# Hop bias moved from an augmented TensorE product to a float32 VectorE add, with the set-up, semaphore counts and PSUM hand-over reworked around it

A Trainium2 kernel in raw Bass, reviewed for correctness before it was run.

## The reference

~~~python
import numpy as np
import jax
import jax.numpy as jnp
def _softmax(x, axis=-1):
    return jax.nn.softmax(x, axis=axis)
def _gelu(x):
    return jax.nn.gelu(x, approximate=True)
def _silu(x):
    return jax.nn.silu(x)
def _sigmoid(x):
    return jax.nn.sigmoid(x)
def _layernorm(x, axis=-1, eps=1e-05):
    m = jnp.mean(x, axis=axis, keepdims=True)
    v = jnp.var(x, axis=axis, keepdims=True)
    return (x - m) / jnp.sqrt(v + eps)
def _scatter_add(tgt, idx, src, axis=0):
    return tgt.at[idx].add(src)
def _segment_sum(src, seg, n):
    return jax.ops.segment_sum(src, seg, n)
kernel_name = 'mk_adj_ffn_d1_adj_r2_02df37'
def setup_inputs(seed: int=0):
    np.random.seed(seed)
    _w = jnp.asarray
    def _rec_inputs():
        import jax
        import jax.numpy as jnp
        _gk = jax.random.key(seed)
        x = -0.0002928 + 1 * jax.random.normal(jax.random.fold_in(_gk, 1), (128, 128, 256), jnp.float32)
        _a = jax.random.bernoulli(jax.random.fold_in(_gk, 2), 0.03125, (128, 128, 128))
        _a = jnp.logical_or(_a, jnp.swapaxes(_a, -1, -2))
        _a = jnp.logical_or(_a, jnp.eye(128, dtype=bool))
        _af = _a.astype(jnp.float32)
        _af = _af * jax.random.uniform(jax.random.fold_in(_gk, 3), (128, 128, 128), jnp.float32, 0.05, 1)
        adj = _af
        return (x, adj)
    x, adj = _rec_inputs()
    def _L0_gnn_setup():
        import jax, jax.numpy as jnp
        import numpy as np
        B, N, DIN, DOUT, K = (4, 1024, 256, 256, 3)
        key = jax.random.key(seed)
        ks = jax.random.split(key, 8)
        X = jax.random.normal(ks[0], (B, N, DIN), dtype=jnp.float32)
        A = jax.random.uniform(ks[1], (B, N, N), dtype=jnp.float32)
        Wv = jax.random.normal(ks[2], (DIN, DOUT), dtype=jnp.float32) * 0.02
        bv = jax.random.normal(ks[3], (DOUT,), dtype=jnp.float32) * 0.02
        aw = jax.random.normal(ks[4], (2 * DOUT, 1), dtype=jnp.float32) * 0.05
        ab = jax.random.normal(ks[5], (1,), dtype=jnp.float32) * 0.05
        Wk = jax.random.normal(ks[6], (K, DIN, DOUT), dtype=jnp.float32) * 0.02
        bk = jax.random.normal(ks[7], (K, DOUT), dtype=jnp.float32) * 0.02
        return {'X': X, 'A': A, 'Wv': Wv, 'bv': bv, 'aw': aw, 'ab': ab, 'Wk': Wk, 'bk': bk}
    _L0_gnn_all = _L0_gnn_setup()
    _L0_gnn_in = {k: v for k, v in _L0_gnn_all.items() if k in ('Wv', 'bv', 'aw', 'ab', 'Wk', 'bk')}
    del _L0_gnn_all
    def _L0_ffn_setup():
        import jax, jax.numpy as jnp
        import numpy as np
        CAPACITY_FACTOR = 1.2
        key = jax.random.key(seed)
        k1, k2, k3 = jax.random.split(key, 3)
        B, S, D, E = (8, 2048, 256, 16)
        x = jax.random.normal(k1, (B, S, D), dtype=jnp.float32)
        switch_w = jax.random.normal(k2, (E, D), dtype=jnp.float32) * 0.02
        switch_b = jnp.zeros((E,), dtype=jnp.float32)
        expert_w = jax.random.normal(k3, (E, D, D), dtype=jnp.float32) * 0.02
        expert_b = jnp.zeros((E, D), dtype=jnp.float32)
        return {'x': x, 'switch_w': switch_w, 'switch_b': switch_b, 'expert_w': expert_w, 'expert_b': expert_b}
    _L0_ffn_all = _L0_ffn_setup()
    _L0_ffn_in = {k: v for k, v in _L0_ffn_all.items() if k in ('switch_w', 'switch_b', 'expert_w', 'expert_b')}
    del _L0_ffn_all
    return {'x': x, 'adj': adj, 'L0_gnn_Wv': _L0_gnn_in['Wv'], 'L0_gnn_bv': _L0_gnn_in['bv'], 'L0_gnn_aw': _L0_gnn_in['aw'], 'L0_gnn_ab': _L0_gnn_in['ab'], 'L0_gnn_Wk': _L0_gnn_in['Wk'], 'L0_gnn_bk': _L0_gnn_in['bk'], 'L0_ffn_switch_w': _L0_ffn_in['switch_w'], 'L0_ffn_switch_b': _L0_ffn_in['switch_b'], 'L0_ffn_expert_w': _L0_ffn_in['expert_w'], 'L0_ffn_expert_b': _L0_ffn_in['expert_b']}
def reference(x, adj, L0_gnn_Wv, L0_gnn_bv, L0_gnn_aw, L0_gnn_ab, L0_gnn_Wk, L0_gnn_bk, L0_ffn_switch_w, L0_ffn_switch_b, L0_ffn_expert_w, L0_ffn_expert_b):
    import jax
    import jax.numpy as jnp
    def _L0_gnn_ref(X, A, Wv, bv, aw, ab, Wk, bk):
        import jax, jax.numpy as jnp
        import numpy as np
        B, N, DIN, DOUT, K = (4, 1024, 256, 256, 3)
        d = Wv.shape[1]
        Xw = X @ Wv + bv
        sj = Xw @ aw[:d, 0]
        si = Xw @ aw[d:, 0]
        e = jax.nn.leaky_relu(sj[:, None, :] + si[:, :, None] + ab[0], negative_slope=0.2)
        alpha_matrix = A * jnp.exp(e)
        transition = alpha_matrix / (jnp.sum(alpha_matrix, axis=-1, keepdims=True) + 1e-12)
        H = jnp.zeros(X.shape[:-1] + (d,), dtype=X.dtype)
        Xk = X
        for k in range(Wk.shape[0]):
            H = H + Xk @ Wk[k] + bk[k]
            Xk = jnp.einsum('bij,bjd->bid', transition, Xk)
        return jax.nn.relu(H)
    def _L0_ffn_ref(x, switch_w, switch_b, expert_w, expert_b):
        import jax, jax.numpy as jnp
        import numpy as np
        CAPACITY_FACTOR = 1.2
        B, S, D = x.shape
        E = switch_w.shape[0]
        N = B * S
        xf = x.reshape(N, D)
        logits = xf @ switch_w.T + switch_b
        probs = jax.nn.softmax(logits, axis=-1)
        route_probs = jnp.max(probs, axis=-1)
        routes = jnp.argmax(probs, axis=-1)
        oh = jax.nn.one_hot(routes, E, dtype=jnp.int32)
        pos = jnp.take_along_axis(jnp.cumsum(oh, axis=0), routes[:, None], axis=1)[:, 0] - 1
        capacity = int(CAPACITY_FACTOR * N / E)
        keep = pos < capacity
        buf = jnp.zeros((E, capacity, D), dtype=xf.dtype).at[routes, pos].set(xf)
        y = jnp.einsum('ecd,efd->ecf', buf, expert_w) + expert_b[:, None, :]
        gathered = y[routes, jnp.minimum(pos, capacity - 1)]
        out = jnp.where(keep[:, None], gathered, xf) * route_probs[:, None]
        return out.reshape(B, S, D)
    x = x + _L0_gnn_ref(_layernorm(x, axis=-1), adj, L0_gnn_Wv, L0_gnn_bv, L0_gnn_aw, L0_gnn_ab, L0_gnn_Wk, L0_gnn_bk)
    x = x + _L0_ffn_ref(_layernorm(x, axis=-1), L0_ffn_switch_w, L0_ffn_switch_b, L0_ffn_expert_w, L0_ffn_expert_b)
    return x
_drawn_inputs = setup_inputs
def setup_inputs(seed=0):
    import zlib
    import numpy as np
    out = dict(_drawn_inputs(seed))
    spreads = {'L0_ffn_switch_b': (0.0, 0.1), 'L0_ffn_expert_b': (0.0, 0.772)}
    factors = {'L0_gnn_Wv': 3.259, 'L0_gnn_bv': 8.0, 'L0_gnn_aw': 3.327}
    for name, (base, spread) in spreads.items():
        noise = np.random.default_rng([zlib.crc32(name.encode()), seed]).standard_normal(out[name].shape)
        drawn = base * np.exp(spread * noise) if base else spread * noise
        out[name] = jnp.asarray(drawn.astype(out[name].dtype))
    for name, factor in factors.items():
        out[name] = (out[name] * factor).astype(out[name].dtype)
    return out
~~~

## The kernel before

This version passed the check below.

Parts that the change does not touch are left out, as marked.

~~~python
from contextlib import ExitStack
import concourse.bass as bass
from concourse import mybir
P = 128
ALU = mybir.AluOpType
ACT = mybir.ActivationFunctionType
F32 = mybir.dt.float32
F32R = mybir.dt.float32r
BF16 = mybir.dt.bfloat16
U32 = mybir.dt.uint32
I32 = mybir.dt.int32
AX_X = mybir.AxisListType.X
EPS = 1e-5
ROW_EPS = 1e-12
SLOPE = 0.2
CAPACITY_FACTOR = 1.2
BODY = 16
G = 4
FILL_AT = 1
NOWHERE = 1.0e6
LAG_X1 = 2
LAG_XFT = 3
LAG_ROUTE = 7
LAG_OUT = 10
LEAD_STATS = 7
LEAD_X0 = 2
LEAD_XT = 1
FIRST_STEP = 4
LAG_TILE = 16
REST = 2
def graph_then_experts(nc, x, adj, WvT, bv, aw, ab, Wk, bk, swT, sb_, ewT, eb, out):
    B, N, D = x.shape
    KT = D // P
    E = swT.shape[1]
    TOK = B * N
    CAP = int(CAPACITY_FACTOR * TOK / E)
    TILES = P * E
    TOP = E * CAP + E - 1
    ROWS = E * (P + CAP)
    TILE_U = E * P
    ROW = D + 4
    NMR, RSTD, PROB, TOKEN = D, D + 1, D + 2, D + 3
    NV = 4
    W0C = D + NV
    PASSES = B // BODY
    RB, RI, RY = 4, 8, 8
    EPP = 2
    NB = BODY // G
    NG = B // G
    WOVEN = B + 1 - FIRST_STEP * G - LAG_TILE
    STEPPED = (NG - FIRST_STEP) * G
    LASTS = 2 * E - 1
    NT = STEPPED + LASTS
    assert N == P and Wk.shape[0] == 3 and B % BODY == 0 and G == 4
    rowbuf = nc.dram_tensor("rowbuf", [ROWS, ROW], F32, kind="Internal").ap()
    parts = nc.dram_tensor("parts", [2, E, D], F32R, kind="Internal").ap()
    with ExitStack() as ctx:
        def sb(name, shape, dt=F32):
            return ctx.enter_context(nc.sbuf_tensor(name, shape, dt))
        def psum(name):
            return ctx.enter_context(nc.psum_tensor(name, [P, 512], F32))
        def sem(name):
            return ctx.enter_context(nc.semaphore(name))
# ... lines 64 to 88 left out
        cjs = sb("cjs", [P, 2])
        w12r = lent[:, 0:4, :].rearrange("p (t k) d -> p t (k d)", t=KT)
        w12h = sb("w12h", [P, KT, 2 * D], F32R)
        w12l = sb("w12l", [P, KT, 2 * D], F32R)
        lent_w = sb("lent_w", [P, KT * W0C])
        w0r = lent_w[:].rearrange("p (t d) -> p t d", t=KT)
        w0h = sb("w0h", [P, KT, W0C], F32R)
        w0l = sb("w0l", [P, KT, W0C], F32R)
        lent_b = sb("lent_b", [P, 3 * D])
        bkr = lent_b[0:2, :].rearrange("p (k d) -> p k d", k=3)
        bks = sb("bks", [2, 2, D])
        bkh = sb("bkh", [P, D], F32R)
        bkl = sb("bkl", [2, D], F32R)
        ebr = sb("ebr", [E, D])
        ebh = sb("ebh", [E, D], F32R)
        ebl = sb("ebl", [E, D], F32R)
        ebp = sb("ebp", [P, E * D], F32R)
        ewr = sb("ewr", [P, EPP, KT, D])
        ewh = sb("ewh", [P, E, KT, D], F32R)
        ewl = sb("ewl", [P, E, KT, D], F32R)
        xin = sb("xin", [P, BODY, D])
        ain = sb("ain", [P, BODY, N])
        rows = sb("rows", [P, BODY, ROW])
        rin = sb("rin", [P, RI, ROW])
        od = sb("od", [P, 2 * G, D])
# ... lines 114 to 173 left out
        kept = sb("kept", [P, E + 1])
        fall = sb("fall", [P, E])
        base = sb("base", [P, LASTS])
        stop = sb("stop", [P, LASTS])
        over = sb("over", [P, LASTS])
        mask = sb("mask", [P, LASTS])
        p16 = sb("p16", [P, 1])
        d_v = sem("d_v")
        d_w = sem("d_w")
        d_bkh = sem("d_bkh")
        d_eb = sem("d_eb")
        d_ebp = sem("d_ebp")
        s_eb = sem("s_eb")
        s_ebz = sem("s_ebz")
        d_ew = [sem(f"d_ew{q}") for q in range(EPP)]
        d_x = [sem(f"d_x{q}") for q in range(NB)]
        d_a = [sem(f"d_a{q}") for q in range(NB)]
        d_fill = sem("d_fill")
        d_scat = [sem(f"d_scat{q}") for q in range(NB)]
# ... lines 193 to 279 left out
        def step_of(i):
            return min(i // G, STEPPED // G) + 1
        def woven(it, k):
            i = it * BODY + k - FIRST_STEP * G - LAG_TILE
            return i if 0 <= i < WOVEN else None
# ... lines 285 to 291 left out
        EW = KT * D
# ... lines 293 to 300 left out
        def _(sp):
# ... lines 302 to 304 left out
            def load(c, q):
                sp.dma_start(xin[:, q * G:(q + 1) * G, :], xd[c]).then_inc(d_x[q], 16)
                sp.dma_start(ain[:, q * G:(q + 1) * G, :], ad[c]).then_inc(d_a[q], 16)
            def load_expert(e):
                if e >= EPP:
                    sp.wait_ge(s_ewl, (e - EPP + 1) * KT)
                sp.dma_start(ewr[:, e % EPP], ewT[e].rearrange("(t p) f -> p t f", p=P)).then_inc(d_ew[e % EPP], 16)
            sp.dma_start(xin[:, 0:G, :], xd[0]).then_inc(d_x[0], 16)
            sp.dma_start(wvt, WvT.rearrange("(t p) d -> p t d", p=P)).then_inc(d_v, 16)
            sp.dma_start(awt[:], aw.rearrange("p (h t) -> p h t", h=2)).then_inc(d_v, 16)
            sp.dma_start(bvt[:], bv).then_inc(d_v, 16)
            sp.dma_start(abt[:], ab.rearrange("(a o) -> a o", a=1).to_broadcast([P, 1])).then_inc(d_v, 16)
            for r in range(2):
                sp.dma_start(bkr[r:r + 1, :, :], bk.rearrange("(a k) d -> a k d", a=1)).then_inc(d_w, 16)
            for kt in range(KT):
                ks = slice(kt * P, (kt + 1) * P)
                sp.dma_start(w12r[:, kt, 0:D], Wk[2, ks, :]).then_inc(d_w, 16)
                sp.dma_start(w12r[:, kt, D:2 * D], Wk[1, ks, :]).then_inc(d_w, 16)
                sp.dma_start(w0r[:, kt, 0:D], Wk[0, ks, :]).then_inc(d_w, 16)
            sp.dma_start(xin[:, G:2 * G, :], xd[1]).then_inc(d_x[1], 16)
            sp.dma_start(ain[:, 0:G, :], ad[0]).then_inc(d_a[0], 16)
            sp.dma_start(swb[:], sb_.rearrange("(a o) -> a o", a=1).to_broadcast([P, E])).then_inc(d_w, 16)
            sp.dma_start(sw[:], swT.rearrange("(t p) e -> p t e", p=P)).then_inc(d_w, 16)
            sp.dma_start(ain[:, G:2 * G, :], ad[1]).then_inc(d_a[1], 16)
            sp.dma_start(ebr[:], eb).then_inc(d_eb, 16)
            sp.wait_ge(s_vc, KT + 4)
            sp.dma_start(bkh[1:2, :].bitcast(F32), bkl[0:1, :].bitcast(F32)).then_inc(d_bkh, 16)
            load(2, 2)
            load_expert(0)
            for q in range(3, NB):
                load(q, q)
            load_expert(1)
            sp.wait_ge(s_eb, 2)
            sp.dma_start(parts[0].bitcast(F32), ebh[:].bitcast(F32)).then_inc(d_ebp, 16)
            sp.dma_start(parts[1].bitcast(F32), ebl[:].bitcast(F32)).then_inc(d_ebp, 16)
            sp.wait_ge(d_ebp, 32)
# ... lines 341 to 359 left out
            for c in range(NG + 3):
# ... lines 361 to 366 left out
                if c + NB < NG:
                    sp.wait_ge(s_x1, (c + 1) * G)
                    load(c + NB, c % NB)
                if 2 * c + 4 < E:
# ... lines 371 to 381 left out
        def _(pool):
            pool.memset(fill, 0.0).then_inc(s_pc, 1)
            pool.wait_ge(s_pc, 1)
            pool.memset(rin[:, RI - 1, TOKEN:ROW], NOWHERE).then_inc(s_fill, 1)
            pool.memset(onesf[:], 1.0).then_inc(s_pc, 1)
            pool.memset(steps_bf[:], float(E)).then_inc(s_pc, 1)
            pool.memset(mhalf[:], -0.5).then_inc(s_pc, 1)
            pool.memset(cvec[:], 0.0).then_inc(s_pc, 1)
            pool.memset(w0r[:, :, D:W0C], 0.0).then_inc(s_pc, 1)
            pool.memset(two_ones[:].bitcast(F32), 0.0).then_inc(s_pc, 1)
            pool.memset(bkh[:].bitcast(F32), 0.0).then_inc(s_pc, 1)
            pool.wait_ge(s_pc, 8)
            pool.memset(two_ones[0:2, :].bitcast(F32), 1.0).then_inc(s_pc, 1)
            pool.affine_select(ident[:], onesf[:], pattern=[[1, P]], compare_op=ALU.is_equal, fill=0.0,
                               base=0, channel_multiplier=-1).then_inc(s_pc, 1)
            pool.affine_select(before_bf[:], steps_bf[:], pattern=[[1, P]], compare_op=ALU.is_gt, fill=0.0,
                               base=0, channel_multiplier=-1).then_inc(s_pc, 1)
            pool.iota(rev[:], pattern=[[0, G], [-1, E]], base=E, channel_multiplier=0,
                      allow_small_or_imprecise_dtypes=True).then_inc(s_pc, 1)
            pool.iota(pos[:, 1, G * E:(G + 1) * E], pattern=[[1, E]], base=0, channel_multiplier=0,
                      allow_small_or_imprecise_dtypes=True).then_inc(s_pc, 1)
            pool.iota(rows[:, 0:G, TOKEN], pattern=[[P, G]], base=0, channel_multiplier=1,
                      allow_small_or_imprecise_dtypes=True).then_inc(s_tok, 1)
            def slot_fn(it, k):
                g = k + LEAD_X0
                if valid(it, g):
# ... lines 408 to 414 left out
                    pool.tensor_scalar(x0[:, g % 2, :], xin[:, g % BODY, :], nm1[:, q, g % G:g % G + 1],
                                       r1[:, q, g % G:g % G + 1], ALU.add, ALU.mult).then_inc(s_x0, 1)
                i = woven(it, k - 1)
                if i is not None:
# ... lines 419 to 426 left out
                if valid(it, g):
# ... lines 428 to 433 left out
                    if g % G == 0:
                        pool.wait_ge(s_slot, bat(it, g) + 1)
                        if not (isinstance(it, int) and it == 0 and g == 0):
# ... lines 437 to 439 left out
                            pool.tensor_scalar(rows[:, r:r + G, TOKEN], rows[:, rp:rp + G, TOKEN],
                                               float(G * P), None, ALU.add).then_inc(s_tok, 1)
                        pool.wait_ge(s_tok, bat(it, g) + 1)
                        alone(pool)
# ... lines 444 to 464 left out
            pool.iota(done[:], pattern=[[1, E]], base=0, channel_multiplier=0,
                      allow_small_or_imprecise_dtypes=True).then_inc(s_tk, 1)
            pool.iota(most[:], pattern=[[1, E]], base=E * CAP, channel_multiplier=0,
                      allow_small_or_imprecise_dtypes=True).then_inc(s_tk, 1)
            pool.iota(nth[:], pattern=[[TILE_U, LASTS]], base=0, channel_multiplier=0,
                      allow_small_or_imprecise_dtypes=True).then_inc(s_tk, 1)
            pool.iota(p16[:], pattern=[[0, 1]], base=0, channel_multiplier=E,
                      allow_small_or_imprecise_dtypes=True).then_inc(s_tk, 1)
            pool.memset(ones_e[:], 1.0).then_inc(s_tk, 1)
            pool.memset(full[:], 0).then_inc(s_tk, 1)
            pool.memset(start[:], 0.0).then_inc(s_tk, 1)
            pool.memset(kept[:], 0.0).then_inc(s_tk, 1)
            pool.memset(step_u[:], 0.0).then_inc(s_tk, 1)
            pool.wait_ge(s_tk, 9)
            pool.iota(step_u[:, :, E - 1], pattern=[[TILE_U, LASTS]], base=TILE_U, channel_multiplier=0,
                      allow_small_or_imprecise_dtypes=True).then_inc(s_tk, 1)
            last_row = pool.to_reg(ROWS - 1)
            top_row = pool.to_reg(TOK - 1)
            pool.memset(ebp[:].bitcast(F32), 0.0).then_inc(s_ebz, 1)
            pool.wait_ge(s_pc, 13)
            phase_a(pool, slot_fn, -LEAD_X0, LAG_OUT)
            for i in range(WOVEN + LAG_OUT - REST - 2, NT):
                scatter(i)
        @block.scalar
        def _(act):
            act.wait_ge(s_fill, 1)
            act.wait_ge(d_w, 16 * (3 * KT + 4))
            act.copy(w12h[:], w12r).then_inc(s_wh, 1)
            def slot_fn(it, k):
                g = k + LEAD_XT
                gx = k - LAG_XFT
                if it == 0 and k == FILL_AT:
                    act.dma_start(rowbuf[0:E * P].rearrange("(p o) r -> p o r", o=E),
                                  fill.rearrange("p (o r) -> p o r", o=1).to_broadcast([P, E, ROW])).then_inc(d_fill, 16)
                if valid(it, g):
                    act.wait_ge(s_x0t, it * BODY + g + 1)
# ... lines 501 to 505 left out
                if valid(it, g):
                    act.wait_ge(s_tt, it * BODY + g + 1)
                    act.copy(tt[:, g % 2, :], ps_t[:, P:2 * P]).then_inc(s_tte, 1)
                go = k - LAG_OUT
                if valid(it, go):
# ... lines 511 to 515 left out
                    act.activation(od[:, b2 * G + j, :], rows[:, go % BODY, 0:D], ACT.Identity,
                                   bias=oc[:, b2, j:j + 1], scale=oa[:, b2, j:j + 1]).then_inc(s_odw, 1)
                if valid(it, g):
                    act.wait_ge(s_tz2, it * BODY + g + 1)
                    act.copy(z1[:, g % 2, :], ps_z12[g % 2][:, D:2 * D]).then_inc(s_z1, 1)
                i = woven(it, k)
                if i is not None:
# ... lines 523 to 533 left out
                if g % G == 0 and valid(it, g):
                    q = g // G % 2
                    act.wait_ge(s_mv2, it * BODY + g + G)
                    act.mul(nm2[:, q, :], mv2[:, q * G:(q + 1) * G, 0], -1.0)
                    act.add(ve2[:, q, :], mv2[:, q * G:(q + 1) * G, 1], EPS).then_inc(s_ve2, 1)
                g = k + LEAD_STATS - G
                if g % G == 0 and valid(it, g):
                    q = g // G % 2
                    act.wait_ge(s_mv1, it * BODY + g + G)
                    act.mul(nm1[:, q, :], mv1[:, q * G:(q + 1) * G, 0], -1.0)
                    act.add(ve1[:, q, :], mv1[:, q * G:(q + 1) * G, 1], EPS).then_inc(s_ve1, 1)
                g = k - LAG_ROUTE
                if g % G == 0 and valid(it, g):
# ... lines 547 to 582 left out
                tile(i)
        @block.vector
        def _(dve):
            vc = [0]
            def link(ins):
                vc[0] += 1
                ins.then_inc(s_vc, 1)
                dve.wait_ge(s_vc, vc[0])
            def set_up():
                dve.wait_ge(d_w, 16 * (3 * KT + 4))
                link(dve.tensor_tensor(bks[:, 0, :], bkr[:, 0, :], bkr[:, 1, :], ALU.add))
                link(dve.tensor_tensor(bks[:, 1, :], bks[:, 0, :], bkr[:, 2, :], ALU.add))
                link(dve.tensor_copy(bkh[0:2, :], bks[:, 1, :]))
                link(dve.tensor_tensor(bkl[:], bks[:, 1, :], bkh[0:2, :].bitcast(F32), ALU.subtract))
                dve.wait_ge(s_wh, 1)
                link(dve.tensor_tensor(w12l[:], w12r, w12h[:].bitcast(F32), ALU.subtract))
                dve.wait_ge(s_pe0, 1)
                for kt in range(KT):
                    dve.tensor_copy(w0r[:, kt, D:D + 2], ps_set[:, 2 * kt:2 * kt + 2])
                link(dve.tensor_copy(cjs[:], ps_set[:, 2 * KT:2 * KT + 2]))
                link(dve.tensor_scalar(w0r[:, :, D + 2], w0r[:, :, D + 1], SLOPE, None, ALU.mult))
                link(dve.tensor_copy(w0h[:], w0r))
                link(dve.tensor_tensor(w0l[:], w0r, w0h[:].bitcast(F32), ALU.subtract))
                link(dve.tensor_tensor(csum[:, 0:1], cjs[:, 0:1], cjs[:, 1:2], ALU.add))
                link(dve.tensor_tensor(cvec[:, 1:2], csum[:, 0:1], abt[:], ALU.add))
                link(dve.tensor_scalar(cvec[:, 2:3], cvec[:, 1:2], SLOPE, None, ALU.mult))
            def expert_biases(it, k):
# ... lines 610 to 612 left out
                if isinstance(it, int) and it == 0 and k == 1:
                    dve.wait_ge(s_eb, 1)
                    dve.tensor_tensor(ebl[:], ebr[:], ebh[:].bitcast(F32), ALU.subtract).then_inc(s_eb, 1)
            def slot_fn(it, k):
                def n(rel):
# ... lines 618 to 622 left out
                names, advances = step(LAG_ROUTE + 5), step(LAG_ROUTE + 6)
                gr = k - LAG_ROUTE
                gp = gr - 1
                routes = gr % G == 0 and valid(it, gr)
                places = gp % G == 0 and valid(it, gp)
                gf = gp - 1
                completes = gf % G == 0 and valid(it, gf)
                g = k - LAG_X1
                if valid(it, g):
                    r = g % BODY
                    dve.wait_ge(s_tz1, n(g))
                    if g % G == 0:
                        ge(dve, d_scat[r // G], it * 16 * G + 16 * G * (g // BODY))
                        ge(dve, s_odw, it * BODY + g - BODY + G)
                    dve.scalar_tensor_tensor(rows[:, r, 0:D], ps_z0[g % 2][:, 0:D], 0.0, xin[:, r, :],
                                             ALU.max, ALU.add).then_inc(s_x1, 1)
                i = woven(it, k - 1)
                if i is not None:
                    finish(i)
                if routes:
                    scaled_logits(it, gr)
                if places:
                    sum_probs(it, gp)
                if completes:
                    norm_field(it, gf)
                g = k + LEAD_XT
                if valid(it, g):
                    dve.wait_ge(s_x0h, n(g))
                    if valid(it, k - LAG_XFT):
                        dve.wait_ge(s_xfe, n(k - LAG_XFT))
                    dve.tensor_tensor(xtl[:, g % 2, :], ps_xt[:, 0:D], xth[:, g % 2, :].bitcast(F32),
                                      ALU.subtract).then_inc(s_x0l, 1)
                if counts is not None:
                    backlog(counts)
# ... lines 657 to 671 left out
                if valid(it, g):
                    dve.wait_ge(s_x1, n(g))
                    dve.bn_stats(st2[:, g % 2, :], rows[:, g % BODY, 0:D]).then_inc(s_st2, 1)
                if routes:
                    top_logit(it, gr)
# ... lines 677 to 679 left out
                if valid(it, g):
                    dve.wait_ge(s_z0, n(g))
                    dve.tensor_tensor(svs[:, g % 2, :], ps_z0[g % 2][:, D:W0C], cvec[:], ALU.add).then_inc(s_sv, 1)
                if counts is not None:
                    running(counts)
# ... lines 685 to 712 left out
                if valid(it, g):
                    if g % G == 0:
                        dve.wait_ge(d_x[g % BODY // G], 16 * it + 16 * (g // BODY) + 16)
                    dve.bn_stats(st1[:, g % 2, :], xin[:, g % BODY, :]).then_inc(s_st1, 1)
                if counts is not None:
                    rises(counts)
# ... lines 719 to 722 left out
                if m is not None:
                    dve.wait_ge(s_ewh, m + 1)
                    dve.tensor_tensor(piece(ewl_f, m), staged(m), piece(ewh_f, m).bitcast(F32),
                                      ALU.subtract).then_inc(s_ewl, 1)
                if counts is not None:
                    steps(counts)
# ... lines 729 to 732 left out
                if valid(it, g):
                    dve.wait_ge(s_e, n(g))
                    dve.tensor_tensor(em[:, c, :], e1[:, c, :], e2[:, c, :], ALU.max).then_inc(s_em, 1)
                if routes:
                    one_hot(it, gr)
                if places:
                    positions(it, gp)
                if valid(it, g):
# ... lines 741 to 743 left out
                    dve.tensor_tensor_reduce(al[:, c, :], ain[:, g % BODY, :], em[:, c, :], 1.0, ROW_EPS,
                                             ALU.mult, ALU.add, rs[:, c:c + 1]).then_inc(s_al, 1)
                if places:
                    own_positions(it, gp)
# ... lines 748 to 767 left out
            NRO = 11
# ... lines 769 to 772 left out
            def centred():
                dve.wait_ge(s_sws, 1)
                dve.scalar_tensor_tensor(
                    swc[:], ps_log[:, 2 * G * E:2 * G * E + E].rearrange("p (o e) -> p o e", o=1)
                    .to_broadcast([P, KT, E]), -1.0 / D, sw[:], ALU.mult, ALU.add).then_inc(s_swc, 1)
            def scaled_logits(it, g):
                b = bat(it, g)
# ... lines 780 to 782 left out
                dve.tensor_tensor(lg[:], per_expert(ps_log[:, g // G % 2 * G * E:(g // G % 2 + 1) * G * E]),
                                  over_experts(rows[:, r:r + G, RSTD]), ALU.mult).then_inc(s_lgr, 1)
            def add_bias(it, g):
                b = bat(it, g)
                dve.wait_ge(s_lgr, b + 1)
                dve.tensor_tensor(lg[:], lg[:], swb[:].rearrange("p (o e) -> p o e", o=1).to_broadcast([P, G, E]),
                                  ALU.add).then_inc(s_lgb, 1)
            def top_logit(it, g):
                dve.wait_ge(s_lgb, bat(it, g) + 1)
                dve.tensor_reduce(mx[:], lg[:], AX_X, ALU.max).then_inc(s_ro, 1)
            def differences(it, g):
                dve.wait_ge(s_ro, bat(it, g) * NRO + 1)
                dve.tensor_tensor(df[:], lg[:], over_experts(mx[:]), ALU.subtract).then_inc(s_df, 1)
            def candidates(it, g):
                dve.wait_ge(s_df, bat(it, g) + 1)
                dve.scalar_tensor_tensor(wr[:], df[:], 0.0, rev[:], ALU.is_equal, ALU.mult).then_inc(s_ro, 1)
            def first_candidate(it, g):
                dve.wait_ge(s_ro, bat(it, g) * NRO + 2)
                dve.tensor_reduce(mr[:], wr[:], AX_X, ALU.max).then_inc(s_ro, 1)
            def one_hot(it, g):
                dve.wait_ge(s_ro, bat(it, g) * NRO + 3)
                dve.tensor_tensor(oh[:, g // G % 2], rev[:], over_experts(mr[:]), ALU.is_equal).then_inc(s_oh, 1)
            def sum_probs(it, g):
                dve.wait_ge(s_ex, bat(it, g) + 1)
                dve.tensor_reduce(sx[:], ex[:], AX_X, ALU.add).then_inc(s_ro, 1)
            def probability(it, g):
                r = g % BODY
                dve.wait_ge(s_ro, bat(it, g) * NRO + 4)
                dve.reciprocal(rows[:, r:r + G, PROB], sx[:]).then_inc(s_ro, 1)
            def positions(it, g):
                b2 = g // G % 2
# ... lines 814 to 816 left out
                dve.tensor_tensor(
                    per_expert(pos[:, b2, :]), per_expert(ps_t[:, 2 * P:2 * P + (G + 1) * E]),
                    pos[:, 1 - b2, G * E:(G + 1) * E].rearrange("p (o e) -> p o e", o=1)
                    .to_broadcast([P, G + 1, E]), ALU.add).then_inc(s_pos, 1)
            def own_positions(it, g):
                b2 = g // G % 2
# ... lines 823 to 825 left out
            def own_rows(it, g):
                dve.wait_ge(s_ro, bat(it, g) * NRO + 6)
                dve.tensor_reduce(slot[:], sel[:], AX_X, ALU.add).then_inc(s_ro, 1)
            def fields(it, g):
                r = g % BODY
# ... lines 831 to 847 left out
            def row_of_token(it, g):
                b, b2, r, f = fields(it, g)
                ge(dve, d_scat[(r // G - 2) % NB], it * 16 * G + 16 * G * ((g // G - 2) // NB + 1))
                dve.scalar_tensor_tensor(idx[:, b2 * G:(b2 + 1) * G], far[:], float(E * P), slot[:], ALU.add,
                                         ALU.add).then_inc(s_slot, 1)
            NPK = 12
            def by_tile(v, n):
# ... lines 855 to 861 left out
            def backlog(c):
# ... lines 863 to 867 left out
                dve.scalar_tensor_tensor(left[:], count_of(c), float(TOP), done[:], ALU.min,
                                         ALU.subtract).then_inc(s_pick, 1)
            def whole_tiles(c):
                after(c, 1)
                dve.tensor_scalar(full[:, 1:1 + E], left[:], -TILE_U, None, ALU.bitwise_and).then_inc(s_pick, 1)
            def running(c):
                after(c, 2)
                dve.tensor_tensor_scan(upto[:], ones_e[:], full[:], 0.0, ALU.mult, ALU.add).then_inc(s_pick, 1)
            def starts(c):
                after(c, 3)
                dve.tensor_tensor(start[:, 0:E], done[:], upto[:, 0:E], ALU.subtract).then_inc(s_pick, 1)
            def passed(c):
                dve.tensor_tensor(past[:, 0:G, :], by_expert(upto[:, 1:1 + E], G), by_tile(nth[:, 0:G], G),
                                  ALU.is_gt).then_inc(s_pick, 1)
            def rises(c):
                after(c, 4)
                dve.tensor_tensor(rise[:], start[:, 0:E], start[:, 1:1 + E], ALU.subtract).then_inc(s_pick, 1)
            def steps(c):
                after(c, 6)
                dve.tensor_tensor(pick[:, 0:G, :], step_u[:, 0:G, :], by_expert(rise[:], G),
                                  ALU.add).then_inc(s_pick, 1)
            def picked(c):
                after(c, 7)
                dve.tensor_tensor(pick[:, 0:G, :], pick[:, 0:G, :], past[:, 0:G, :], ALU.mult).then_inc(s_pick, 1)
            def tile_rows(c):
                after(c, 8)
                i = (c - FIRST_STEP) * G
                with nc.allow_low_precision(reason="whole numbers, summed in float32 and below 2**24"):
                    dve.tensor_reduce(tab_row[:, i:i + G], pick[:, 0:G, :], AX_X, ALU.add).then_inc(s_pick, 1)
            def tile_experts(c):
                after(c, 9)
# ... lines 899 to 901 left out
            def reached(c):
                dve.scalar_tensor_tensor(want[:], start[:, 0:E], float(G * TILE_U), done[:], ALU.add,
                                         ALU.max).then_inc(s_pick, 1)
            def limits(c):
                dve.tensor_tensor(have[:], full[:, 1:1 + E], done[:], ALU.add).then_inc(s_pick, 1)
            def advanced(c):
                after(c, 11)
# ... lines 909 to 949 left out
            def low(i):
                dve.wait_ge(b_hi, i + 1)
                src = ps_tile if i < WOVEN else ps_bx[i % 3]
                dve.tensor_tensor(xtl[:, xr(i), :], src[:, 0:D], xth[:, xr(i), :].bitcast(F32),
                                  ALU.subtract).then_inc(b_lo, 1)
            def finish(i):
                c, r = i % RY, i % RI
                src = ps_tile[:, D:2 * D] if i < WOVEN else ps_by[i % 2][:, 0:D]
# ... lines 958 to 961 left out
                else:
                    dve.tensor_tensor(tok[:, c:c + 1], rin[:, r, TOKEN:ROW], mask[:, i - STEPPED:i - STEPPED + 1],
                                      ALU.max)
                dve.scalar_tensor_tensor(yo[:, c, :], src, rin[:, r, PROB:PROB + 1],
                                         rin[:, r, 0:D], ALU.mult, ALU.add).then_inc(b_fin, 1)
            def tile(i):
                if i + 2 < NT:
                    low(i + 2)
                finish(i)
            dve.wait_ge(s_pc, 13)
            dve.wait_ge(d_v, 16 * 4)
            for t in range(KT):
                link(dve.tensor_scalar(bvb[:, t, :], onesf[:], bvt[:, t:t + 1], None, ALU.mult))
            for k in range(-LEAD_STATS, -LEAD_STATS + G + 1):
                slot_fn(0, k)
            set_up()
            phase_a(dve, slot_fn, -LEAD_STATS + G + 1, LAG_OUT)
            for i in range(WOVEN + LAG_OUT - REST - 1, NT):
                tile(i)
        @block.tensor
        def _(pe):
            pe.wait_ge(d_v, 16 * 4)
            pe.wait_ge(s_vc, KT)
            for kt in range(KT):
                for t in range(KT):
                    pe.matmul(ps_set[:, 2 * kt:2 * kt + 2], wvt[:, t, kt * P:(kt + 1) * P], awt[:, :, t],
                              start=(t == 0), stop=(t == KT - 1))
            for t in range(KT):
                mm = pe.matmul(ps_set[:, 2 * KT:2 * KT + 2], bvb[:, t, :], awt[:, :, t],
                               start=(t == 0), stop=(t == KT - 1))
            mm.then_inc(s_pe0, 1)
            def product(psum_out, part, lhs_h, lhs_l, rhs_h, rhs_l, start=False, stop=False):
                return pe.matmul(psum_out, lhs_l if part == 2 else lhs_h, rhs_l if part == 1 else rhs_h,
                                 start=start, stop=stop, skip_group_check=True)
            PARTS = [(part, t) for part in range(3) for t in range(KT)]
            def slot_fn(it, k):
# ... lines 998 to 1012 left out
                if valid(it, gx):
                    pe.wait_ge(s_x1, n(gx))
                    for t in range(KT):
                        mm = pe.transpose(ps_xt[:, D + t * P:D + (t + 1) * P], rows[:, gx % BODY, t * P:(t + 1) * P],
                                          ident[:])
                    mm.then_inc(s_xft, 1)
                if valid(it, g):
                    pe.wait_ge(s_x0, n(g))
                    for t in range(KT):
                        mm = pe.transpose(ps_xt[:, t * P:(t + 1) * P], x0[:, g % 2, t * P:(t + 1) * P], ident[:])
                    mm.then_inc(s_x0t, 1)
                if valid(it, k):
                    if isinstance(it, int) and it * BODY + k == 0:
                        pe.wait_ge(d_w, 16 * (3 * KT + 4))
                        pe.wait_ge(s_vc, KT + 12)
                    if valid(it, k - 2):
                        pe.wait_ge(s_z1, n(k - 2))
                    times_w(ps_z12[c][:], w12h, w12l, PARTS[:3], False)
                g = k - 1
                d = g % 2
                if valid(it, g):
                    pe.wait_ge(s_tm, n(g))
                    gr = k - LAG_ROUTE - 2
                    if gr % G == 0 and valid(it, gr):
                        pe.wait_ge(s_pos, bat(it, gr) + 1)
                    pe.transpose(ps_t[:, P:2 * P], tm[:, d, :], ident[:]).then_inc(s_tt, 1)
                if valid(it, k):
                    if valid(it, k - 2):
                        pe.wait_ge(s_x1, n(k - 2))
                    times_w(ps_z0[c][:, 0:W0C], w0h, w0l, PARTS, True).then_inc(s_z0, 1)
                if valid(it, g):
                    pe.wait_ge(s_tte, n(g))
                    pe.wait_ge(s_z2, n(g))
                    pe.matmul(ps_z12[d][:, D:2 * D], tt[:, d, :], z2[:, d, :], start=False, stop=True,
                              skip_group_check=True).then_inc(s_tz2, 1)
                i = woven(it, k)
                if i is not None:
                    turn(i)
                gr = k - LAG_ROUTE - 1
                if gr % G == 0 and valid(it, gr):
# ... lines 1053 to 1060 left out
                    pe.matmul(ps_t[:, o:o + G * E], before_bf[:], ohf, start=False, stop=True,
                              skip_group_check=True).then_inc(s_pre, 1)
                if valid(it, k):
                    times_w(ps_z12[c][:], w12h, w12l, PARTS[3:4], False)
                    pe.wait_ge(s_sv, n(k))
                    pe.transpose(ps_t[:, 0:P], svs[:, c, 0:1].to_broadcast([P, P]), ident[:]).then_inc(s_st, 1)
                    times_w(ps_z12[c][:], w12h, w12l, PARTS[4:], True).then_inc(s_z12, 1)
                if valid(it, gx):
                    j = gx % G
# ... lines 1070 to 1073 left out
                    if j == 0:
                        ge(pe, s_lgr, bat(it, gx))
                    for t in range(KT):
                        mm = pe.matmul(ps_log[:, (b2 * G + j) * E:(b2 * G + j + 1) * E], xft[:, t * P:(t + 1) * P], swc[:, t, :],
                                       start=(t == 0), stop=(t == KT - 1), skip_group_check=True)
                    if j == G - 1:
                        mm.then_inc(s_log, 1)
                if valid(it, g):
                    pe.wait_ge(s_z1, n(g))
                    pe.matmul(ps_z0[d][:, 0:D], tt[:, d, :], z1[:, d, :], start=False, stop=False,
                              skip_group_check=True)
                    if isinstance(it, int) and it * BODY + g == 0:
                        pe.wait_ge(d_bkh, 16)
                    pe.matmul(ps_z0[d][:, 0:D], two_ones[:], bkh[:], start=False, stop=True,
                              skip_group_check=True).then_inc(s_tz1, 1)
                if it * BODY + k == 1:
                    for t in range(KT):
                        mm = pe.matmul(ps_log[:, 2 * G * E:2 * G * E + E], onesf[:], sw[:, t, :],
                                       start=(t == 0), stop=(t == KT - 1))
                    mm.then_inc(s_sws, 1)
                i = woven(it, k)
                if i is not None:
                    expert(i)
                if it * BODY + k == B + REST:
                    for i in range(2):
                        turn(WOVEN + i)
                i = tailed(it, k)
                if i is not None:
                    tile(i)
            def turn(i):
# ... lines 1104 to 1111 left out
                dst = ps_tile if i < WOVEN else ps_bx[i % 3]
                for t in range(KT):
                    mm = pe.transpose(dst[:, t * P:(t + 1) * P], x0[:, xr(i), t * P:(t + 1) * P], ident[:])
                mm.then_inc(b_xt, 1)
            def expert(i):
                if i == 0:
                    pe.wait_ge(d_ebp, 48)
                    pe.wait_ge(s_ewl, E * KT)
                if i == WOVEN:
                    pe.wait_ge(s_x1, B)
                if i >= WOVEN + 2:
                    pe.wait_ge(b_fin, i - 1)
                pe.wait_ge(s_tab, step_of(i))
                e = pe.value_load(tab_exp[0:1, i:i + 1], min_val=0, max_val=E - 1)
                pe.wait_ge(b_lo, i + 1)
                y = ps_tile[:, D:2 * D] if i < WOVEN else ps_by[i % 2][:, 0:D]
                c = xr(i)
                for part, t in PARTS:
                    ts = slice(t * P, (t + 1) * P)
# ... lines 1131 to 1133 left out
                pe.matmul(y, two_ones[:], ebp[:, bass.ds(e * D, D)], start=False, stop=True,
                          skip_group_check=True).then_inc(b_y, 1)
            def tile(i):
                if i + 2 < NT:
# ... lines 1138 to 1142 left out
def kernel(x, adj, L0_gnn_Wv, L0_gnn_bv, L0_gnn_aw, L0_gnn_ab, L0_gnn_Wk, L0_gnn_bk, L0_ffn_switch_w,
# ... lines 1144 to 1156 left out
    for name, a in ins.items():
        a = np.ascontiguousarray(a)
        arrays[f"in_{name}"] = a
        args.append(nc.dram_tensor(f"in_{name}", a.shape, mybir.dt.from_np(a.dtype), kind="ExternalInput").ap())
    out = nc.dram_tensor("out_0", list(x.shape), mybir.dt.float32, kind="ExternalOutput").ap()
# ... lines 1162 to 1165 left out
~~~

## The change

The sum of the three hop biases used to enter each graph's PSUM accumulation as a two-row high/low matmul against `two_ones`, which needed a split pair, a zeroed 128-row operand and a small DMA between partitions. This version broadcasts `bk` to all partitions, sums it once into `bias`, and lets VectorE add it while taking `ps_z0` out of PSUM into a two-slot buffer `hb`. The ReLU and residual add then read `hb` from SBUF. TensorE saves one matmul per graph and gets the `ps_z0` bank back at `s_hb`, earlier than at `s_x1`.

~~~diff
--- before.py
+++ after.py
@@ -94,12 +94,11 @@
         w0r = lent_w[:].rearrange("p (t d) -> p t d", t=KT)
         w0h = sb("w0h", [P, KT, W0C], F32R)
         w0l = sb("w0l", [P, KT, W0C], F32R)
         lent_b = sb("lent_b", [P, 3 * D])
-        bkr = lent_b[0:2, :].rearrange("p (k d) -> p k d", k=3)
-        bks = sb("bks", [2, 2, D])
-        bkh = sb("bkh", [P, D], F32R)
-        bkl = sb("bkl", [2, D], F32R)
+        bkr = lent_b[:].rearrange("p (k d) -> p k d", k=3)
+        bias = sb("bias", [P, D])
+        hb = sb("hb", [P, 2, D])
         ebr = sb("ebr", [E, D])
         ebh = sb("ebh", [E, D], F32R)
         ebl = sb("ebl", [E, D], F32R)
         ebp = sb("ebp", [P, E * D], F32R)
@@ -179,9 +178,9 @@
         mask = sb("mask", [P, LASTS])
         p16 = sb("p16", [P, 1])
         d_v = sem("d_v")
         d_w = sem("d_w")
-        d_bkh = sem("d_bkh")
+        s_hb = sem("s_hb")
         d_eb = sem("d_eb")
         d_ebp = sem("d_ebp")
         s_eb = sem("s_eb")
         s_ebz = sem("s_ebz")
@@ -313,10 +312,9 @@
             sp.dma_start(wvt, WvT.rearrange("(t p) d -> p t d", p=P)).then_inc(d_v, 16)
             sp.dma_start(awt[:], aw.rearrange("p (h t) -> p h t", h=2)).then_inc(d_v, 16)
             sp.dma_start(bvt[:], bv).then_inc(d_v, 16)
             sp.dma_start(abt[:], ab.rearrange("(a o) -> a o", a=1).to_broadcast([P, 1])).then_inc(d_v, 16)
-            for r in range(2):
-                sp.dma_start(bkr[r:r + 1, :, :], bk.rearrange("(a k) d -> a k d", a=1)).then_inc(d_w, 16)
+            sp.dma_start(bkr, bk.rearrange("(a k) d -> a k d", a=1).to_broadcast([P, 3, D])).then_inc(d_w, 16)
             for kt in range(KT):
                 ks = slice(kt * P, (kt + 1) * P)
                 sp.dma_start(w12r[:, kt, 0:D], Wk[2, ks, :]).then_inc(d_w, 16)
                 sp.dma_start(w12r[:, kt, D:2 * D], Wk[1, ks, :]).then_inc(d_w, 16)
@@ -326,10 +324,8 @@
             sp.dma_start(swb[:], sb_.rearrange("(a o) -> a o", a=1).to_broadcast([P, E])).then_inc(d_w, 16)
             sp.dma_start(sw[:], swT.rearrange("(t p) e -> p t e", p=P)).then_inc(d_w, 16)
             sp.dma_start(ain[:, G:2 * G, :], ad[1]).then_inc(d_a[1], 16)
             sp.dma_start(ebr[:], eb).then_inc(d_eb, 16)
-            sp.wait_ge(s_vc, KT + 4)
-            sp.dma_start(bkh[1:2, :].bitcast(F32), bkl[0:1, :].bitcast(F32)).then_inc(d_bkh, 16)
             load(2, 2)
             load_expert(0)
             for q in range(3, NB):
                 load(q, q)
@@ -388,10 +384,9 @@
             pool.memset(mhalf[:], -0.5).then_inc(s_pc, 1)
             pool.memset(cvec[:], 0.0).then_inc(s_pc, 1)
             pool.memset(w0r[:, :, D:W0C], 0.0).then_inc(s_pc, 1)
             pool.memset(two_ones[:].bitcast(F32), 0.0).then_inc(s_pc, 1)
-            pool.memset(bkh[:].bitcast(F32), 0.0).then_inc(s_pc, 1)
-            pool.wait_ge(s_pc, 8)
+            pool.wait_ge(s_pc, 7)
             pool.memset(two_ones[0:2, :].bitcast(F32), 1.0).then_inc(s_pc, 1)
             pool.affine_select(ident[:], onesf[:], pattern=[[1, P]], compare_op=ALU.is_equal, fill=0.0,
                                base=0, channel_multiplier=-1).then_inc(s_pc, 1)
             pool.affine_select(before_bf[:], steps_bf[:], pattern=[[1, P]], compare_op=ALU.is_gt, fill=0.0,
@@ -480,16 +475,16 @@
                       allow_small_or_imprecise_dtypes=True).then_inc(s_tk, 1)
             last_row = pool.to_reg(ROWS - 1)
             top_row = pool.to_reg(TOK - 1)
             pool.memset(ebp[:].bitcast(F32), 0.0).then_inc(s_ebz, 1)
-            pool.wait_ge(s_pc, 13)
+            pool.wait_ge(s_pc, 12)
             phase_a(pool, slot_fn, -LEAD_X0, LAG_OUT)
             for i in range(WOVEN + LAG_OUT - REST - 2, NT):
                 scatter(i)
         @block.scalar
         def _(act):
             act.wait_ge(s_fill, 1)
-            act.wait_ge(d_w, 16 * (3 * KT + 4))
+            act.wait_ge(d_w, 16 * (3 * KT + 3))
             act.copy(w12h[:], w12r).then_inc(s_wh, 1)
             def slot_fn(it, k):
                 g = k + LEAD_XT
                 gx = k - LAG_XFT
@@ -588,13 +583,11 @@
                 vc[0] += 1
                 ins.then_inc(s_vc, 1)
                 dve.wait_ge(s_vc, vc[0])
             def set_up():
-                dve.wait_ge(d_w, 16 * (3 * KT + 4))
-                link(dve.tensor_tensor(bks[:, 0, :], bkr[:, 0, :], bkr[:, 1, :], ALU.add))
-                link(dve.tensor_tensor(bks[:, 1, :], bks[:, 0, :], bkr[:, 2, :], ALU.add))
-                link(dve.tensor_copy(bkh[0:2, :], bks[:, 1, :]))
-                link(dve.tensor_tensor(bkl[:], bks[:, 1, :], bkh[0:2, :].bitcast(F32), ALU.subtract))
+                dve.wait_ge(d_w, 16 * (3 * KT + 3))
+                link(dve.tensor_tensor(bias[:], bkr[:, 0, :], bkr[:, 1, :], ALU.add))
+                link(dve.tensor_tensor(bias[:], bias[:], bkr[:, 2, :], ALU.add))
                 dve.wait_ge(s_wh, 1)
                 link(dve.tensor_tensor(w12l[:], w12r, w12h[:].bitcast(F32), ALU.subtract))
                 dve.wait_ge(s_pe0, 1)
                 for kt in range(KT):
@@ -628,18 +621,24 @@
                 gf = gp - 1
                 completes = gf % G == 0 and valid(it, gf)
                 g = k - LAG_X1
                 if valid(it, g):
+                    dve.wait_ge(s_tz1, n(g))
+                    if g > 1 or it > 0:
+                        dve.wait_ge(s_x1, it * BODY + g - 1)
+                    dve.tensor_tensor(hb[:, g % 2, :], ps_z0[g % 2][:, 0:D], bias[:], ALU.add).then_inc(s_hb, 1)
+                i = woven(it, k - 1)
+                if i is not None:
+                    finish(i)
+                g = k - LAG_X1
+                if valid(it, g):
                     r = g % BODY
-                    dve.wait_ge(s_tz1, n(g))
                     if g % G == 0:
                         ge(dve, d_scat[r // G], it * 16 * G + 16 * G * (g // BODY))
                         ge(dve, s_odw, it * BODY + g - BODY + G)
-                    dve.scalar_tensor_tensor(rows[:, r, 0:D], ps_z0[g % 2][:, 0:D], 0.0, xin[:, r, :],
-                                             ALU.max, ALU.add).then_inc(s_x1, 1)
-                i = woven(it, k - 1)
-                if i is not None:
-                    finish(i)
+                    dve.wait_ge(s_hb, n(g))
+                    dve.scalar_tensor_tensor(rows[:, r, 0:D], hb[:, g % 2, :], 0.0, xin[:, r, :], ALU.max,
+                                             ALU.add).then_inc(s_x1, 1)
                 if routes:
                     scaled_logits(it, gr)
                 if places:
                     sum_probs(it, gp)
@@ -967,9 +966,9 @@
             def tile(i):
                 if i + 2 < NT:
                     low(i + 2)
                 finish(i)
-            dve.wait_ge(s_pc, 13)
+            dve.wait_ge(s_pc, 12)
             dve.wait_ge(d_v, 16 * 4)
             for t in range(KT):
                 link(dve.tensor_scalar(bvb[:, t, :], onesf[:], bvt[:, t:t + 1], None, ALU.mult))
             for k in range(-LEAD_STATS, -LEAD_STATS + G + 1):
@@ -1022,10 +1021,10 @@
                         mm = pe.transpose(ps_xt[:, t * P:(t + 1) * P], x0[:, g % 2, t * P:(t + 1) * P], ident[:])
                     mm.then_inc(s_x0t, 1)
                 if valid(it, k):
                     if isinstance(it, int) and it * BODY + k == 0:
-                        pe.wait_ge(d_w, 16 * (3 * KT + 4))
-                        pe.wait_ge(s_vc, KT + 12)
+                        pe.wait_ge(d_w, 16 * (3 * KT + 3))
+                        pe.wait_ge(s_vc, KT + 10)
                     if valid(it, k - 2):
                         pe.wait_ge(s_z1, n(k - 2))
                     times_w(ps_z12[c][:], w12h, w12l, PARTS[:3], False)
                 g = k - 1
@@ -1037,9 +1036,9 @@
                         pe.wait_ge(s_pos, bat(it, gr) + 1)
                     pe.transpose(ps_t[:, P:2 * P], tm[:, d, :], ident[:]).then_inc(s_tt, 1)
                 if valid(it, k):
                     if valid(it, k - 2):
-                        pe.wait_ge(s_x1, n(k - 2))
+                        pe.wait_ge(s_hb, n(k - 2))
                     times_w(ps_z0[c][:, 0:W0C], w0h, w0l, PARTS, True).then_inc(s_z0, 1)
                 if valid(it, g):
                     pe.wait_ge(s_tte, n(g))
                     pe.wait_ge(s_z2, n(g))
@@ -1079,19 +1078,10 @@
                     if j == G - 1:
                         mm.then_inc(s_log, 1)
                 if valid(it, g):
                     pe.wait_ge(s_z1, n(g))
-                    pe.matmul(ps_z0[d][:, 0:D], tt[:, d, :], z1[:, d, :], start=False, stop=False,
-                              skip_group_check=True)
-                    if isinstance(it, int) and it * BODY + g == 0:
-                        pe.wait_ge(d_bkh, 16)
-                    pe.matmul(ps_z0[d][:, 0:D], two_ones[:], bkh[:], start=False, stop=True,
+                    pe.matmul(ps_z0[d][:, 0:D], tt[:, d, :], z1[:, d, :], start=False, stop=True,
                               skip_group_check=True).then_inc(s_tz1, 1)
-                if it * BODY + k == 1:
-                    for t in range(KT):
-                        mm = pe.matmul(ps_log[:, 2 * G * E:2 * G * E + E], onesf[:], sw[:, t, :],
-                                       start=(t == 0), stop=(t == KT - 1))
-                    mm.then_inc(s_sws, 1)
                 i = woven(it, k)
                 if i is not None:
                     expert(i)
                 if it * BODY + k == B + REST:
@@ -1117,9 +1107,9 @@
                 if i == 0:
                     pe.wait_ge(d_ebp, 48)
                     pe.wait_ge(s_ewl, E * KT)
                 if i == WOVEN:
-                    pe.wait_ge(s_x1, B)
+                    pe.wait_ge(s_hb, B)
                 if i >= WOVEN + 2:
                     pe.wait_ge(b_fin, i - 1)
                 pe.wait_ge(s_tab, step_of(i))
                 e = pe.value_load(tab_exp[0:1, i:i + 1], min_val=0, max_val=E - 1)
~~~

## The check

The check is the build for the chip, then a run in the instruction-level simulator with its race detector on. The run must end, and the outputs must be finite and agree with the reference within bounds. The ways it can end:

A. it passes
B. a data race: two accesses to the same memory (SBUF, PSUM or DRAM) that nothing orders, a PSUM bank conflict among them
C. a semaphore race: a wait that different increments can meet, or an increment or clear that is not ordered with a wait and can change what the wait sees
D. deadlock or hang: instructions wait on each other for ever, whether the build finds the cycle, the simulator stops, or the run times out
E. NaN or inf turns up in an output or on the way
F. wrong values: finite, but they differ from the reference by more than the check allows
G. a read of memory that was never written or still holds another tile's data, or an access out of bounds
H. the build refuses the kernel: no space, an operand or instruction that the hardware rules do not allow, or a check of the builder such as low-precision accumulation
I. the chip stops the program with an error

## The review, before the run

**Set-up counts.** `d_w` now receives one broadcast `bk` load, 3·KT weight loads, `swb` and `sw`. That is 3·KT+3, and all three visible waits use it.

`s_pc` reaches 7 before the second `two_ones` memset. Five more Pool instructions bring it to 12, matching the `wait_ge(s_pc, 12)` lines on Pool and VectorE.

`s_vc` gets KT from `bvb`. `set_up` then adds two for the bias and eight more (`w12l`, `cjs`, the sloped `w0r` column, `w0h`, `w0l`, `csum`, two of `cvec`). That is KT+10, as TensorE waits.

The SP wait on `s_vc` and the `d_bkh` DMA leave together with their only visible consumer.

**Shapes and space.** `bkr` is [P, 3, D], and the source is broadcast to `[P, 3, D]`. `bias` and `hb` take 3 KiB per partition, while `bks`, `bkh` and `bkl` released 4 KiB. The in-place second bias sum follows a linked wait. `lent_b` is now written on every partition rather than two, under the same `d_w` and `s_vc` ordering. Its later borrowers are not shown.

**`hb`.** Slot g%2 was last read by the `s_x1` instruction of graph g−2, which brings the count to g−1 within the pass. `dve.wait_ge(s_x1, it * BODY + g - 1)` is exactly that. The read of `hb` follows `dve.wait_ge(s_hb, n(g))`. BODY is even, so parity holds across passes.

**`ps_z0`.** Its last matmul is now `tt @ z1` with `stop=True` and the `s_tz1` increment. VectorE waits on that before the add. TensorE reopens the bank after `s_hb` n(k−2), when the only reader of columns 0:D has finished. Columns D:W0C are covered by the `s_sv` wait of the earlier slot. At the tail, `s_hb >= B` covers the same PSUM reads. The add has one PSUM input, which VectorE allows.

**Numerics.** The bias is added in plain float32 instead of as a high/low pair, so nothing is lost.

**`s_sws`: the place that deserves least trust.** The hunk that drops the bias matmul also drops the next block on TensorE. That block ran at `it * BODY + k == 1` and multiplied `onesf` by `sw` into `ps_log[:, 2 * G * E:2 * G * E + E]`, ending in `mm.then_inc(s_sws, 1)`. It has nothing to do with the hop bias. It forms the column sums of the switch weights, which centre them for the folded layernorm.

No added line issues that product again, and no added line increments `s_sws`. The consumer remains: `centred()` on VectorE begins with `dve.wait_ge(s_sws, 1)`, reads those `ps_log` columns and signals `s_swc`. The count therefore stays at 0 against a threshold of 1. A second increment in the unshown parts is implausible, because the old block was the producer of these columns.

The call to `centred()` is not shown. It must come early, since the router matmul at `gx = k - LAG_XFT` reads `swc` and its first graph falls at k = 3.

VectorE is one in-order stream, so once it reaches that wait it issues nothing more. `s_x1`, `s_hb`, `s_x0l`, `s_sv` and `s_al` stop. TensorE then stalls on one of them or on the missing `swc`. ScalarE and Pool follow, and SP stalls at `wait_ge(s_x1, (c + 1) * G)`. No engine can release the others.

The wait also stops VectorE before it could read the unwritten `ps_log` columns, so neither a NaN nor wrong logits come first. The work before that point is ordered as checked above, so no race was found to report earlier.

Chances: A 2%, B 2%, C 1%, D 92%, E 0.5%, F 0.5%, G 1%, H 1%, I 0%.

Forecast: D

## The result

The version deadlocked.

~~~text
DeadlockException: Deadlock detected!
simulate(): machine quiescent with 18 timeline(s) still parked — deadlock:
  core 0 I-13253: parked on DeviceAcquire { device: Engine { engine: PE, component: WAIT_STAGE }, role: OTHER, parts: DeviceParts { mask: 65535, mode: 0 } }
  core 0 I-13253: parked on SemWait { wait: SyncWait { sync_type: semaphore, id: 139, ant_name: Some("s_sv"), wait_mode: sem_ge_imm, wait_value: Some(3), wait_reg: None }, receive_overhead_ns: 29 }
  core 0 I-13254: parked on DeviceAcquire { device: Engine { engine: PE, component: WAIT_STAGE }, role: OTHER, parts: DeviceParts { mask: 65535, mode: 0 } }
  core 0 I-13255: parked on DeviceAcquire { device: Engine { engine: PE, component: WAIT_STAGE }, role: OTHER, parts: DeviceParts { mask: 65535, mode: 0 } }
  core 0 I-13257: parked on DeviceAcquire { device: Engine { engine: PE, component: WAIT_STAGE }, role: OTHER, parts: DeviceParts { mask: 65535, mode: 0 } }
  core 0 I-13259: parked on DeviceAcquire { device: Engine { engine: PE, component: WAIT_STAGE }, role: OTHER, parts: DeviceParts { mask: 65535, mode: 0 } }
  core 0 I-2525: parked on SemWait { wait: SyncWait { sync_type: semaphore, id: 135, ant_name: Some("s_x0t"), wait_mode: sem_ge_imm, wait_value: Some(5), wait_reg: None }, receive_overhead_ns: 8 }
  core 0 I-3724: parked on SemWait { wait: SyncWait { sync_type: semaphore, id: 142, ant_name: Some("s_st"), wait_mode: sem_ge_imm, wait_value: Some(3), wait_reg: None }, receive_overhead_ns: 4 }
  core 0 I-6808: parked on SemWait { wait: SyncWait { sync_type: semaphore, id: 158, ant_name: Some("s_sws"), wait_mode: sem_ge_imm, wait_value: Some(1), wait_reg: None }, receive_overhead_ns: 7 }
  core 0 I-6810: parked on DeviceAcquire { device: Engine { engine: DVE, component: WAIT_STAGE }, role: OTHER, parts: DeviceParts { mask: 65535, mode: 0 } }
  core 0 I-6812: parked on DeviceAcquire { device: Engine { engine: DVE, component: WAIT_STAGE }, role: OTHER, parts: DeviceParts { mask: 65535, mode: 0 } }
  core 0 I-6814: parked on DeviceAcquire { device: Engine { engine: DVE, component: WAIT_STAGE }, role: OTHER, parts: DeviceParts { mask: 65535, mode: 0 } }
  core 0 I-83: parked on SemWait { wait: SyncWait { sync_type: semaphore, id: 175, ant_name: Some("s_ewl"), wait_mode: sem_ge_imm, wait_value: Some(2), wait_reg: None }, receive_overhead_ns: 0 }
  Core 0: DVE is stuck at I-6808 (TensorScalarPtr, kernel.py:774): s_sws (Sem158) is 0 and must be >= 1. Nothing found on this core adds to it.
[cut]
~~~

## The repair

A later version passed the same check. Against the failing version:

~~~diff
--- before.py
+++ after.py
@@ -1075,18 +1075,23 @@
                     for t in range(KT):
                         mm = pe.matmul(ps_log[:, (b2 * G + j) * E:(b2 * G + j + 1) * E], xft[:, t * P:(t + 1) * P], swc[:, t, :],
                                        start=(t == 0), stop=(t == KT - 1), skip_group_check=True)
                     if j == G - 1:
                         mm.then_inc(s_log, 1)
                 if valid(it, g):
                     pe.wait_ge(s_z1, n(g))
                     pe.matmul(ps_z0[d][:, 0:D], tt[:, d, :], z1[:, d, :], start=False, stop=True,
                               skip_group_check=True).then_inc(s_tz1, 1)
+                if it * BODY + k == 1:
+                    for t in range(KT):
+                        mm = pe.matmul(ps_log[:, 2 * G * E:2 * G * E + E], onesf[:], sw[:, t, :],
+                                       start=(t == 0), stop=(t == KT - 1))
+                    mm.then_inc(s_sws, 1)
                 i = woven(it, k)
                 if i is not None:
                     expert(i)
                 if it * BODY + k == B + REST:
                     for i in range(2):
                         turn(WOVEN + i)
                 i = tailed(it, k)
                 if i is not None:
                     tile(i)
~~~

## Why

**The fault.** One hunk on TensorE removes two things. It removes the bias product with `bkh`, which VectorE replaces. It also removes the block under `if it * BODY + k == 1:`, which multiplies `onesf` by `sw` into `ps_log[:, 2 * G * E:2 * G * E + E]` and ends in `mm.then_inc(s_sws, 1)`. No added line takes over that second job.

The consumer on VectorE is untouched. `centred()` opens with `dve.wait_ge(s_sws, 1)` and reads those same columns of `ps_log`. The semaphore had a single increment in the program and now has none. The tool states this directly: "s_sws (Sem158) is 0 and must be >= 1. Nothing found on this core adds to it."

**Code order.** In the earlier version the producer stood on TensorE in the slot where `it * BODY + k` is 1, after the `s_tz1` matmul. VectorE's wait stands at the head of `centred()`, whose call is in lines left out. In the failing version the waiter is still there and the holder does not exist. The root is therefore a missing increment and not a cycle of waits. The other parked engines are consequences of it.

**How it spreads.**
- VectorE is in order and is parked at I-6808, reported as a TensorScalarPtr at kernel.py:774. I-6810, I-6812 and I-6814 are held behind it at VectorE's wait stage.
- TensorE is parked at I-13253 on `s_sv` >= 3. In its code, `times_w(ps_z0[c][:, 0:W0C], w0h, w0l, PARTS, True).then_inc(s_z0, 1)` comes before `pe.wait_ge(s_sv, n(k))` in the same slot. The printed increment of `s_sv` is VectorE's add into `svs`, and the one that would bring the count to 3 is never issued. If `n(k)` is `it * BODY + k + 1`, the form ScalarE writes out, the value 3 means k = 2 of the first pass. TensorE is then already past the slot where the deleted block stood.
- I-83 waits for `s_ewl` >= 2. The SP wait is `(e - EPP + 1) * KT`, with KT = 256/128 = 2 and EPP = 2, so this fits `load_expert(2)`. `s_ewl` is raised by VectorE's subtraction into `ewl_f`, which also stays behind the parked instruction.

The waits on `s_x0t` >= 5 and `s_st` >= 3 name semaphores that TensorE raises, and TensorE is stalled.

**The repair.** It puts the loop of matmuls and its `mm.then_inc(s_sws, 1)` back in the old place, and nothing else. This is a cure. The columns that `centred()` reads are written again, and the increment sits on the last matmul that writes them.

Deleting the wait would only silence the hang (not run). `centred()` would then read PSUM columns that no printed line writes.

The passing version keeps `bias`, `hb`, `s_hb`, the broadcast load of `bk`, and the new counts 3·KT+3, 12 and KT+10. None of those had any part in the failure.

**Not settled.** The report is cut, and it does not name the engines of I-83, I-2525 and I-3724. The slot in which `centred()` is called is not printed either.

## On a chip

Yes. The code holds no increment of `s_sws`, so VectorE would wait for ever on a chip too, and the Trainium skill's page "Debugging Trainium Hangs" lists unsatisfiable semaphore waits as a cause of kernel hangs that end in an execution timeout. No run on a chip is shown.

## The review in hindsight

The deciding step was: "No added line issues that product again, and no added line increments `s_sws`." It treated the deleted block as a job of its own and followed its semaphore to a surviving consumer, `dve.wait_ge(s_sws, 1)`. The tool reported exactly that wait. Clearing the bias path also held up, because the passing version keeps it unchanged.

One detail was off. The review wrote "SP stalls at `wait_ge(s_x1, (c + 1) * G)`". The report instead shows a wait for `s_ewl` >= 2, which fits SP's `load_expert(2)`. That call is in lines left out, so the exact parking place should have been left open. The forecast did not depend on it.

## What to carry to other kernels

When a change deletes instructions, list every increment on the deleted lines and look for waits on those semaphores that survive. An adjacent block can be swept out with the intended one. Do the same for the data those instructions wrote. Where a surviving wait guards a read that still needs the values, restore the producer and do not drop the wait.
